# A change to a kernel

A Trainium2 kernel in raw Bass. Each change is traced through the code before it is run; then its result is given, and at the end why.

## The inputs

From the reference program:

~~~python
kernel_name = 'mk_prb_d1_jaxref_r4_49d362'
~~~

The reference program's inputs, by name, type and shape:

~~~text
L0_attn_x: float32 [4, 512, 512]
L0_attn_Win: float32 [2048, 512]
L0_attn_Wconv: float32 [1024, 1, 4]
L0_attn_bconv: float32 [1024]
L0_attn_Wx: float32 [160, 1024]
L0_attn_Wdt: float32 [1024, 128]
L0_attn_bdt: float32 [1024]
L0_attn_Wout: float32 [512, 1024]
L0_attn_A_log: float32 [1024, 16]
L0_attn_D: float32 [1024]
L0_ffn_w_gating: float32 [2, 512, 2048]
L0_ffn_w_linear: float32 [2048, 512]
~~~

## The kernel

This version passes the check below. Parts that the changes do not touch are left out, as marked.

~~~python
from contextlib import ExitStack
import concourse.bass as bass
from concourse import mybir
F32 = mybir.dt.float32
F32R = mybir.dt.float32r
BF16 = mybir.dt.bfloat16
FP8 = mybir.dt.float8e4
U8 = mybir.dt.uint8
ALU = mybir.AluOpType
ACT = mybir.ActivationFunctionType
P = 128
B, L, H = 4, 512, 512
DI, N, TAPS, R = 1024, 16, 4, 128
HID = 2048
T = B * L
HT = H // P
LT = L // P
KU = DI // P
EPS = 1e-5
FP8_MAX = 240.0
Z_CAP = 30.0
C_TAP, C_BCONV, C_BDT, C_D, NCOL = 0, 4, 5, 6, 7
CHUNK = 2048
CHUNKS = (2 * H // P * HID + HID // P * H) // CHUNK
CHUNKS_PER_B = CHUNKS // B
NS = 2
G = N // NS
G_AHEAD = G - 2
G_PER_B = G_AHEAD // (B - 1)
SLOTS = 4
WINS = 4
DTS = 4
EARLY = 5
PRODS = 8
M = N - 1
PROD0_ADDED = 8
BANKS = 2
HIDS = (3, 3, 3, 3, 4)
FFN_UNITS, MOST = len(HIDS), max(HIDS)
FFN, FFN_COPIED = (1, 4, 4, 4, 1), (6, 8, 8, 8, 6)
OUT_B, OUT_B_ADDED = (7, 0, 0, 0), (13, 6, 6, 6)
GATE = (11, 11, 11, 11, 11, 10, 11, 9)
OUT_A = {4: 8, 5: 0, 6: 0, 7: 0}
OUT_A_ADDED = {(4, 15): 0, (5, 5): 1, (6, 5): 2, (7, 5): 3}
LIN = {4: (), 5: ((0, 6),), 6: ((1, 4), (2, 8)), 7: ((3, 5),)}
LIN_MADE = {h: k for k in LIN for h, _ in LIN[k]}
LIN_COPIED = {(5, 13): 0, (6, 11): 1, (6, 15): 2, (7, 12): 3}
BACK = 3
def build(nc, x, xT, win_hs, win_gate, wdt, wx, cols, alog, wffn, wout, outT):
    dram = [nc.dram_tensor(name, shape, dt, kind="Internal").ap() for name, shape, dt in (
        ("xnT_d", [B, P, HT * L], F32), ("xn8_d", [B, P, HT * L], U8), ("unit_d", [B * KU, P, 3 * L], F32),
        ("bc_d", [B, 2 * N, L], F32), ("w8_d", [CHUNKS, P, CHUNK], U8))]
    with ExitStack() as both:
        ident = both.enter_context(nc.sbuf_tensor("ident", [P, P], F32))
        neg_a = both.enter_context(nc.sbuf_tensor("neg_a", [P, KU, N], F32))
        b_head = both.enter_context(nc.sbuf_tensor("b_head", [P, G_AHEAD * NS, L], F32))
        c_head = both.enter_context(nc.sbuf_tensor("c_head", [P, G_AHEAD * NS, L], F32))
        unit = both.enter_context(nc.sbuf_tensor("unit", [P, 2, 3, L], F32))
        b_head_loaded = both.enter_context(nc.semaphore("b_head_loaded"))
        c_loaded = [both.enter_context(nc.semaphore(f"c_loaded{g}")) for g in range(G)]
        unit_loaded = [both.enter_context(nc.semaphore(f"unit_loaded{i}")) for i in range(2)]
        ahead = b_head, c_head, unit, b_head_loaded, c_loaded, unit_loaded
        block_a(nc, x, win_hs, wx, wdt, cols, alog, wffn, ident, neg_a, ahead, dram)
        block_b(nc, xT, win_gate, wout, outT, ident, neg_a, ahead, dram)
def block_a(nc, x, win_hs, wx, wdt, cols, alog, wffn, ident, neg_a, ahead, dram):
    xnT_d, xn8_d, unit_d, bc_d, w8_d = dram
    b_head, c_head, unit, b_head_loaded, c_loaded, unit_loaded = ahead
    with ExitStack() as ctx:
        def sb(name, shape, dt=F32):
            return ctx.enter_context(nc.sbuf_tensor(name, shape, dt))
        def ps(name, shape):
            return ctx.enter_context(nc.psum_tensor(name, shape, F32))
        def sem(name):
            return ctx.enter_context(nc.semaphore(name))
        x_rest = c_head
        stats = sb("stats", [P, LT, 6])
        moments = sb("moments", [P, LT, 2])
        vare, sd, rstd, newton = (sb(n, [P, LT]) for n in ("vare", "sd", "rstd", "newton"))
        xnT = sb("xnT", [P, HT, L])
        xnT_hi = sb("xnT_hi", [P, HT, L], F32R)
        xnT_lo = sb("xnT_lo", [P, HT, L], F32R)
        xn8 = sb("xn8", [P, HT, L], U8)
        cols_sb = sb("cols_sb", [P, KU, NCOL])
        win_rest = sb("win_rest", [P, 2, HT * P])
        unit_rows = unit[:, :, :, :].rearrange("p i w l -> p (i w) l")
        xn = unit_rows[:, 0:LT, :]
        win_sb = [unit_rows[:, LT, :], unit_rows[:, LT + 1, :], win_rest[:, 0, :], win_rest[:, 1, :]]
        win_hi = sb("win_hi", [P, KU, HT * P], F32R)
        win_lo = sb("win_lo", [P, KU, HT * P], F32R)
        wx_hi = sb("wx_hi", [P, KU, R + 2 * N], F32R)
        wx_lo = sb("wx_lo", [P, KU, R + 2 * N], F32R)
        wdt_sb = sb("wdt_sb", [P, DI])
        conv = sb("conv", [P, 2, L])
        hs = sb("hs", [P, KU, L])
        hs_hi = sb("hs_hi", [P, 2, L], F32R)
        hs_lo = sb("hs_lo", [P, 2, L], F32R)
        hsd = sb("hsd", [P, 2, L])
        dtin = sb("dtin", [P, L])
        bc = sb("bc", [2 * N, L])
        soft = sb("soft", [P, 3, L])
        dt_du = sb("dt_du", [P, DTS, 2, L])
        wf = sb("wf", [P, CHUNK])
        wx_sb = wf[:, 0:KU * (R + 2 * N)].rearrange("p (k r) -> p k r", k=KU)
        w8 = sb("w8", [P, CHUNK], U8)
        tp = [ps(f"tp{i}", [P, L]) for i in range(2)]
        proj = [ps(f"proj{i}", [P, L]) for i in range(3)]
        dt_ps = ps("dt_ps", [P, L])
        bc_ps = ps("bc_ps", [P, L])
        z_bank = [ps("z_ps", [P, L]), dt_ps, bc_ps]
        ident_zero, ident_ready = sem("ident_zero"), sem("ident_ready")
        const_loaded, wdt_loaded = sem("const_loaded"), sem("wdt_loaded")
        alog_loaded, neg_a_ready = sem("alog_loaded"), sem("neg_a_ready")
        x_loaded, x_rest_loaded = sem("x_loaded"), sem("x_rest_loaded")
        var_ready, sd_ready = sem("var_ready"), sem("sd_ready")
        xn_ready, xn_used = sem("xn_ready"), sem("xn_used")
        tp_ready, xnT_ready, xnT_stored = sem("tp_ready"), sem("xnT_ready"), sem("xnT_stored")
        xn8_stored = sem("xn8_stored")
        wf_loaded, w8_ready, w8_stored = sem("wf_loaded"), sem("w8_ready"), sem("w8_stored")
        win_loaded, win_split = [sem(f"win_loaded{i}") for i in range(WINS)], sem("win_split")
        win_hi_ready, wx_hi_ready, wx_split = sem("win_hi_ready"), sem("wx_hi_ready"), sem("wx_split")
        lo_ready = sem("lo_ready")
        hs_hi_ready, hs_lo_ready, ssm_summed = sem("hs_hi_ready"), sem("hs_lo_ready"), sem("ssm_summed")
        proj_ready, tap_ready, conv_ready, hs_ready = sem("proj_ready"), sem("tap_ready"), sem("conv_ready"), sem("hs_ready")
        hsd_ready, hsd_stored = sem("hsd_ready"), [sem(f"hsd_stored{i}") for i in range(2)]
        ssm_copied, bc_stored = sem("ssm_copied"), sem("bc_stored")
        dt_mm, z_ready, exp_done, soft_ready = sem("dt_mm"), sem("z_ready"), sem("exp_done"), sem("soft_ready")
        dt_ready, du_ready = sem("dt_ready"), sem("du_ready")
        dt_du_stored = [sem(f"dt_du_stored{i}") for i in range(DTS)]
        dve_done = sem("dve_done")
        waited = sem("waited")
        block = ctx.enter_context(nc.Block())
        def row(tensor, n):
            return tensor[bass.ds(n, 1), :, :].rearrange("o p n -> p (o n)")
        def run_batches(eng, body):
            with eng.Fori(0, B - 1) as b:
                body(b, False)
            body(B - 1, True)
        @block.sync
        def _(sp):
            def wait(semaphore, value):
                sp.wait_ge(semaphore, value)
                sp.sem_inc(waited, 1)
            def load_x(b):
                tiles = x_rest[:, (b - 1) * LT:b * LT, :] if b else xn
                sp.dma_start(tiles, x[b * L:(b + 1) * L, :].rearrange("(t p) h -> p t h", p=P)
                             ).then_inc(x_rest_loaded if b else x_loaded, 16)
            def load_chunk(c):
                sp.dma_start(wf[:, :], row(wffn, c)).then_inc(wf_loaded, 16)
            load_x(0)
            for k in range(KU):
                if k == 2:
                    sp.dma_start(cols_sb[:, :, :], cols).then_inc(const_loaded, 16)
                    load_x(1)
                    sp.dma_start(wx_sb, wx).then_inc(const_loaded, 16)
                if k == WINS:
                    load_x(2)
                    load_x(3)
                    sp.dma_start(neg_a[:, :, :], alog).then_inc(alog_loaded, 16)
                if k >= WINS:
                    sp.wait_ge(win_split, k - WINS + 1)
                sp.dma_start(win_sb[k % WINS], win_hs[:, k, :]).then_inc(win_loaded[k % WINS], 16)
            sp.dma_start(wdt_sb[:, :], wdt).then_inc(wdt_loaded, 16)
            sp.wait_ge(wx_split, 1)
            load_chunk(0)
            def body(b, last):
                def chunk(i):
                    c = b * CHUNKS_PER_B + i
                    wait(w8_ready, c + 1)
                    sp.dma_start(row(w8_d, c), w8[:, :]).then_inc(w8_stored, 16)
                    if not (last and i == CHUNKS_PER_B - 1):
                        load_chunk(c + 1)
                if last:
                    for i in range(2):
                        wait(hsd_stored[i], 16 * (B - 1) * (KU // 2) + 16)
                        wait(dt_du_stored[i], 16 * (B - 1) * (KU // DTS) + 16)
                    wait(win_split, KU)
                    wait(xn_used, B)
                wait(xnT_ready, b * HT + HT + 2)
                sp.dma_start(row(xnT_d, b), xnT[:, :, :].rearrange("p k l -> p (k l)")).then_inc(xnT_stored, 16)
                sp.dma_start(row(xn8_d, b), xn8[:, :, :].rearrange("p k l -> p (k l)")).then_inc(xn8_stored, 16)
                for k in range(KU):
                    if k % 3 == 0:
                        chunk(k // 3)
                    wait(hsd_ready, b * KU + k + 2)
                    sp.dma_start(row(unit_d, b * KU + k)[:, 2 * L:3 * L], hsd[:, k % 2, :]).then_inc(hsd_stored[k % 2], 16)
                    if last and k < G_AHEAD:
                        sp.dma_start(c_head[:, k * NS:(k + 1) * NS, :].rearrange("p n l -> p (n l)"),
                                     bc_d[0:1, N + k * NS:N + (k + 1) * NS, :].rearrange("o n l -> o (n l)").broadcast_to([P, NS * L])
                                     ).then_inc(c_loaded[k], 16)
                    elif last:
                        u = k - G_AHEAD
                        sp.dma_start(unit[:, u, :, :].rearrange("p w l -> p (w l)"), row(unit_d, u)).then_inc(unit_loaded[u], 16)
                wait(ssm_copied, b + 1)
                sp.dma_start(row(bc_d, b), bc[:, :]).then_inc(bc_stored, 16)
                if not last:
                    wait(bc_stored, 32)
                    first, states = b * (G_PER_B * NS), G_PER_B * NS
                    sp.dma_start(b_head[:, bass.ds(first, states), :].rearrange("p n l -> p (n l)"),
                                 bc_d[0:1, bass.ds(first, states), :].rearrange("o n l -> o (n l)").broadcast_to([P, states * L])
                                 ).then_inc(b_head_loaded, 16)
                for k in range(KU):
                    wait(du_ready, b * KU + k + 1 + KU)
                    sp.dma_start(row(unit_d, b * KU + k)[:, 0:2 * L], dt_du[:, k % DTS, :, :].rearrange("p w l -> p (w l)")
                                 ).then_inc(dt_du_stored[k % DTS], 16)
            run_batches(sp, body)
            for stored in (xnT_stored, xn8_stored, bc_stored):
                wait(stored, 16 * B + 16)
            wait(w8_stored, 16 * CHUNKS + 16)
            for stored in hsd_stored:
                wait(stored, 16 * B * (KU // 2) + 16)
            for stored in dt_du_stored:
                wait(stored, 16 * B * (KU // DTS) + 16)
        @block.gpsimd
        def _(pool):
            nc.gpsimd.memset(ident[:, :], 0.0).then_inc(ident_zero, 1)
            pool.wait_ge(ident_zero, 1)
            nc.gpsimd.affine_select(out=ident[:, :], in_=ident[:, :], compare_op=ALU.not_equal, fill=1.0,
                                    base=0, pattern=[[-1, P]], channel_multiplier=1).then_inc(ident_ready, 1)
            for k in range(KU):
                pool.wait_ge(win_hi_ready, k + 1)
                nc.gpsimd.tensor_tensor(win_lo[:, k, :], win_sb[k % WINS], win_hi[:, k, :], ALU.subtract).then_inc(win_split, 1)
                if k == WINS:
                    pool.wait_ge(wx_hi_ready, 1)
                    nc.gpsimd.tensor_tensor(wx_lo[:, :, :], wx_sb, wx_hi[:, :, :], ALU.subtract).then_inc(wx_split, 1)
            def body(b, last):
                for k in range(KU):
                    pool.wait_ge(hs_hi_ready, b * KU + k + 1)
                    pool.wait_ge(ssm_summed, b * KU + k + 1)
                    nc.gpsimd.tensor_tensor(hs_lo[:, k % 2, :], hs[:, k, :], hs_hi[:, k % 2, :], ALU.subtract).then_inc(hs_lo_ready, 1)
                for k in range(KU):
                    pool.wait_ge(dt_ready, b * KU + k + 1 + KU)
                    nc.gpsimd.tensor_tensor(dt_du[:, k % DTS, 1, :], dt_du[:, k % DTS, 0, :], hs[:, k, :], ALU.mult).then_inc(du_ready, 1)
            run_batches(pool, body)
        @block.vector
        def _(dve):
            LN_LINKS, CONV_LINKS = 7, TAPS - 2
            links = [0]
            def link(ins):
                links[0] += 1
                ins.then_inc(dve_done, 1)
                dve.wait_ge(dve_done, links[0])
            def statistics(x_tile):
                for t in range(LT):
                    ins = nc.vector.bn_stats(out=stats[:, t, :], in_=x_tile(t))
                link(ins)
                dve.sem_inc(waited, 1)
                for t in range(LT):
                    ins = nc.vector.bn_aggr(out=moments[:, t, :], in_=stats[:, t, :])
                link(ins)
                nc.vector.tensor_scalar(vare[:, :], moments[:, :, 1], EPS, None, ALU.add).then_inc(var_ready, 1)
            def normalise(b, x_tile):
                dve.wait_ge(sd_ready, b + 1)
                link(nc.vector.reciprocal(rstd[:, :], sd[:, :]))
                link(nc.vector.tensor_tensor(newton[:, :], rstd[:, :], rstd[:, :], ALU.mult))
                link(nc.vector.tensor_tensor(newton[:, :], newton[:, :], vare[:, :], ALU.mult))
                link(nc.vector.tensor_scalar(newton[:, :], newton[:, :], -0.5, 1.5, ALU.mult, ALU.add))
                link(nc.vector.tensor_tensor(rstd[:, :], rstd[:, :], newton[:, :], ALU.mult))
                for t in range(LT):
                    ins = nc.vector.tensor_scalar(xn[:, t, :], x_tile(t), moments[:, t, 0:1], rstd[:, t:t + 1],
                                                  ALU.subtract, ALU.mult)
                ins.then_inc(xn_ready, 1)
            def low_tiles(b, first, last):
                for h in range(first, last):
                    dve.wait_ge(xnT_ready, b * HT + h + 1 + 2)
                    nc.vector.tensor_tensor(xnT_lo[:, h, :], xnT[:, h, :], xnT_hi[:, h, :], ALU.subtract).then_inc(lo_ready, 1)
# ... lines 266 to 275 left out
            def convolve(b, k):
                dve.wait_ge(tap_ready, b * KU + k + 1)
                for back in range(1, TAPS):
                    ins = nc.vector.scalar_tensor_tensor(
                        out=conv[:, k % 2, back:L], in0=proj[k % 3][:, 0:L - back],
                        scalar=cols_sb[:, k, C_TAP + TAPS - 1 - back:C_TAP + TAPS - back],
                        in1=conv[:, k % 2, back:L], op0=ALU.mult, op1=ALU.add)
                    if back < TAPS - 1:
                        link(ins)
                ins.then_inc(conv_ready, 1)
# ... lines 286 to 289 left out
            def body(b, last):
                def next_tile(t):
                    return x_rest[:, bass.ds(b * LT + t, 1), :].rearrange("p o h -> p (o h)")
                links[0] = b * (LN_LINKS + KU * CONV_LINKS) + LN_LINKS + CONV_LINKS
                for k in range(KU):
                    if k > 0:
                        convolve(b, k)
                    if k == 2 and not last:
                        statistics(next_tile)
                    if k == 3 and not last:
                        dve.wait_ge(xn_used, b + 1)
                        normalise(b + 1, next_tile)
                    if k in (1, 4, 7):
                        c = b * CHUNKS_PER_B + k // 3
                        dve.wait_ge(wf_loaded, c * 16 + 16)
                        dve.wait_ge(w8_stored, c * 16 + 16)
                        dve.sem_inc(waited, 1)
                        nc.vector.tensor_scalar(w8[:, :].bitcast(FP8), wf[:, :], FP8_MAX, -FP8_MAX,
                                                ALU.min, ALU.max, saturate=False).then_inc(w8_ready, 1)
                if not last:
                    low_tiles(b + 1, 0, HT - 1)
                def capped(k):
                    dve.wait_ge(dt_mm, b * KU + k + 1)
                    if k >= 3:
                        dve.wait_ge(dt_ready, b * KU + k - 2 + KU)
                    nc.vector.tensor_scalar(soft[:, k % 3, :], z_bank[k % 3][:, :], cols_sb[:, k, C_BDT:C_BDT + 1], Z_CAP,
                                            ALU.add, ALU.min).then_inc(z_ready, 1)
                capped(0)
                capped(1)
                if not last:
                    low_tiles(b + 1, HT - 1, HT)
                for k in range(KU):
                    dve.wait_ge(soft_ready, b * KU + k + 1)
                    dve.wait_ge(dt_du_stored[k % DTS], b * (16 * KU // DTS) + 16 * (k // DTS) + 16)
                    nc.vector.scalar_tensor_tensor(
                        out=dt_du[:, k % DTS, 0, :], in0=z_bank[k % 3][:, :], scalar=cols_sb[:, k, C_BDT:C_BDT + 1],
                        in1=soft[:, k % 3, :], op0=ALU.add, op1=ALU.max).then_inc(dt_ready, 1)
                    if k + 2 < KU:
                        capped(k + 2)
                    if k == KU - 2 and not last:
                        convolve(b + 1, 0)
            run_batches(dve, body)
        @block.scalar
        def _(act):
            def copy_tiles(b, first, last):
                for h in range(first, last):
                    act.wait_ge(tp_ready, b * HT + h + 1)
                    if h == 0:
                        act.wait_ge(xnT_stored, b * 16 + 16)
                        act.wait_ge(xn8_stored, b * 16 + 16)
                    nc.scalar.activation(xnT_hi[:, h, :], tp[h % 2][:, :], ACT.Copy)
                    nc.scalar.activation(xn8[:, h, :].bitcast(FP8), tp[h % 2][:, :], ACT.Copy, saturate=False)
                    nc.scalar.activation(xnT[:, h, :], tp[h % 2][:, :], ACT.Copy).then_inc(xnT_ready, 1)
            def deviation(b):
                act.wait_ge(var_ready, b + 1)
                nc.scalar.activation(sd[:, :], vare[:, :], ACT.Sqrt).then_inc(sd_ready, 1)
            act.sem_inc(xnT_ready, 2)
            act.sem_inc(ssm_summed, 2)
            act.sem_inc(du_ready, KU)
            act.sem_inc(hsd_ready, 1)
            deviation(0)
            copy_tiles(0, 0, HT)
            act.wait_ge(const_loaded, 32)
            nc.scalar.activation(wx_hi[:, :, :], wx_sb, ACT.Copy).then_inc(wx_hi_ready, 1)
            def newest_tap(b, k):
                act.wait_ge(proj_ready, b * KU + k + 1)
                if k >= 2:
                    act.wait_ge(hs_ready, b * KU + k - 1)
                nc.scalar.activation(conv[:, k % 2, :], proj[k % 3][:, :], ACT.Identity,
                                     bias=cols_sb[:, k, C_BCONV:C_BCONV + 1],
                                     scale=cols_sb[:, k, C_TAP + TAPS - 1:C_TAP + TAPS]).then_inc(tap_ready, 1)
            newest_tap(0, 0)
            act.wait_ge(alog_loaded, 16)
            nc.scalar.activation(neg_a[:, :, :], neg_a[:, :, :], ACT.Exp).then_inc(neg_a_ready, 1)
            def body(b, last):
                def silu(k):
                    act.wait_ge(conv_ready, b * KU + k + 1)
                    act.wait_ge(du_ready, b * KU + k + 1)
                    if k == 0:
                        act.wait_ge(hsd_ready, b * KU + 1)
                    nc.scalar.activation(hs[:, k, :], conv[:, k % 2, :], ACT.Silu).then_inc(hs_ready, 1)
                def high_part(k):
                    act.wait_ge(hs_ready, b * KU + k + 1)
                    act.wait_ge(ssm_summed, b * KU + k + 1)
                    nc.scalar.activation(hs_hi[:, k % 2, :], hs[:, k, :], ACT.Copy).then_inc(hs_hi_ready, 1)
                def skip_term(k):
                    act.wait_ge(hs_ready, b * KU + k + 1)
                    act.wait_ge(hsd_stored[k % 2], b * (16 * KU // 2) + 16 * (k // 2) + 16)
                    nc.scalar.activation(hsd[:, k % 2, :], hs[:, k, :], ACT.Copy,
                                         scale=cols_sb[:, k, C_D:C_D + 1]).then_inc(hsd_ready, 1)
                for k in range(1, KU):
                    newest_tap(b, k)
                    silu(k - 1)
                    high_part(k - 1)
                    if k >= 2:
                        skip_term(k - 2)
                    if k == 3 and not last:
                        deviation(b + 1)
                if not last:
                    copy_tiles(b + 1, 0, 1)
                silu(KU - 1)
                high_part(KU - 1)
                skip_term(KU - 2)
                if not last:
                    copy_tiles(b + 1, 1, HT - 1)
                act.wait_ge(ssm_summed, b * KU + KU + 2)
                act.wait_ge(bc_stored, b * 16 + 16)
                nc.scalar.activation(dtin[:, :], dt_ps[:, :], ACT.Copy)
                nc.scalar.activation(bc[:, :], bc_ps[0:2 * N, :], ACT.Copy).then_inc(ssm_copied, 1)
                nc.scalar.preload_act_table_set("natural_log_exp_and_others")
                if not last:
                    copy_tiles(b + 1, HT - 1, HT)
                skip_term(KU - 1)
                for k in range(KU):
                    act.wait_ge(z_ready, b * KU + k + 1)
                    nc.scalar.activation(soft[:, k % 3, :], soft[:, k % 3, :], ACT.Exp).then_inc(exp_done, 1)
                    act.wait_ge(exp_done, b * KU + k + 1)
                    nc.scalar.activation(soft[:, k % 3, :], soft[:, k % 3, :], ACT.Ln, bias=1.0).then_inc(soft_ready, 1)
                    if k == KU - 3 and not last:
                        newest_tap(b + 1, 0)
            run_batches(act, body)
        @block.tensor
        def _(pe):
            def transposes(b, first, last):
                for h in range(first, last):
                    if h == 0:
                        pe.wait_ge(xn_ready, b + 1)
                    pe.wait_ge(xnT_ready, b * HT + h + 1)
                    for t in range(LT):
                        ins = nc.tensor.transpose(tp[h % 2][:, t * P:(t + 1) * P], xn[:, t, h * P:(h + 1) * P], ident[:, :])
                    ins.then_inc(tp_ready, 1)
            def products(bank, hi, lo, high, low, start, stop):
                nc.tensor.matmul(bank, hi, low, start=start, stop=False)
                nc.tensor.matmul(bank, lo, high, start=False, stop=False)
                return nc.tensor.matmul(bank, hi, high, start=False, stop=stop)
            def project(b, k):
                if k >= 3:
                    pe.wait_ge(conv_ready, b * KU + k - 2)
                if k == 0:
                    pe.wait_ge(xnT_ready, b * HT + HT + 2)
                    pe.wait_ge(lo_ready, b * HT + HT)
                pe.wait_ge(win_split, k + 1)
                for h in range(HT):
                    part = slice(h * P, (h + 1) * P)
                    ins = products(proj[k % 3][:, :], win_hi[:, k, part], win_lo[:, k, part], xnT_hi[:, h, :], xnT_lo[:, h, :],
                                   h == 0, h == HT - 1)
                    if k == 0 and h == 0:
                        ins.then_inc(xn_used, 1)
                ins.then_inc(proj_ready, 1)
            for stored in [xnT_stored, xn8_stored, bc_stored, w8_stored] + hsd_stored + dt_du_stored:
                pe.sem_inc(stored, 16)
            pe.wait_ge(ident_ready, 1)
            transposes(0, 0, HT)
            project(0, 0)
            project(0, 1)
            pe.wait_ge(const_loaded, 32)
            pe.wait_ge(wx_split, 1)
            pe.wait_ge(wdt_loaded, 16)
            def body(b, last):
                def ssm_inputs(k):
                    pe.wait_ge(hs_lo_ready, b * KU + k + 1)
                    if k == 0:
                        pe.wait_ge(dt_ready, b * KU + KU)
                    high, low = hs_hi[:, k % 2, :], hs_lo[:, k % 2, :]
                    products(dt_ps[:, :], wx_hi[:, k, 0:R], wx_lo[:, k, 0:R], high, low, k == 0, k == KU - 1)
                    products(bc_ps[0:2 * N, :], wx_hi[:, k, R:], wx_lo[:, k, R:], high, low, k == 0, k == KU - 1
                             ).then_inc(ssm_summed, 1)
                def project_dt(k):
                    if k >= 3:
                        pe.wait_ge(dt_ready, b * KU + k - 2 + KU)
                    nc.tensor.matmul(z_bank[k % 3][:, :], wdt_sb[:, k * P:(k + 1) * P], dtin[:, :],
                                     start=True, stop=True).then_inc(dt_mm, 1)
                for k in range(2, KU):
                    project(b, k)
                    if k >= 3:
                        ssm_inputs(k - 3)
                if not last:
                    transposes(b + 1, 0, 2)
                ssm_inputs(KU - 3)
                ssm_inputs(KU - 2)
                if not last:
                    transposes(b + 1, 2, 3)
                ssm_inputs(KU - 1)
                if not last:
                    transposes(b + 1, 3, 4)
                pe.wait_ge(ssm_copied, b + 1)
                for k in range(KU):
                    project_dt(k)
                    if k in (2, 5) and not last:
                        project(b + 1, k // 3)
            run_batches(pe, body)
def pe_pieces(k):
    pieces = [[] for _ in range(1 + N)]
    def group(first, name, h=0):
        for c in range(4):
            pieces[first + c].append((name, h, c))
    if k < FFN_UNITS:
        for i in range(2 * HIDS[k]):
            pieces[FFN[k] + i].append(("ffn", i, 0))
    if k < HT:
        group(OUT_B[k], "out_b", k)
    else:
        group(OUT_A[k], "out_a", k - HT)
        for h, first in LIN[k]:
            group(first, "lin", h)
    group(GATE[k], "gate")
    return pieces
def bank_plan():
    order = []
    for k in range(KU):
        for pieces in pe_pieces(k):
            order += [(k, name, h) for name, h, c in pieces if c == 0]
    plan = {}
    for n, group in enumerate(order):
        twice = [(g, True, i) for i, g in enumerate(order)] + [(g, False, i) for i, g in enumerate(order[:n])]
        plan[group] = (n % BANKS, [(g, wrapped) for g, wrapped, i in reversed(twice) if i % BANKS == n % BANKS][:3])
    return plan
def block_b(nc, xT, win_gate, wout, outT, ident, neg_a, ahead, dram):
    xnT_d, xn8_d, unit_d, bc_d, w8_d = dram
    b_head, c_head, unit, b_head_loaded, c_loaded, unit_loaded = ahead
    plan = bank_plan()
    with ExitStack() as ctx:
        def sb(name, shape, dt=F32):
            return ctx.enter_context(nc.sbuf_tensor(name, shape, dt))
        def ps(name, shape):
            return ctx.enter_context(nc.psum_tensor(name, shape, F32))
        def sem(name):
            return ctx.enter_context(nc.semaphore(name))
        b_all = [b_head[:, g * NS:(g + 1) * NS, :] for g in range(G_AHEAD)]
        b_all += [sb(f"b_all{g}", [P, NS, L])[:, :, :] for g in range(G_AHEAD, G)]
        c_all = [c_head[:, g * NS:(g + 1) * NS, :] for g in range(G_AHEAD)]
        c_all += [sb(f"c_all{g}", [P, NS, L])[:, :, :] for g in range(G_AHEAD, G)]
        wgate = sb("wgate", [P, 2, HT * P])
        xnT = sb("xnT_b", [P, HT, L])
        xn8 = sb("xn8_b", [P, HT, L], U8)
        wout_sb = sb("wout_sb", [P, KU, H])
        wlin = sb("wlin", [P, HID // P, H], U8)
        wffn = sb("wffn", [P, 2, MOST, HT, 2, P], U8)
        y2 = sb("y2", [P, KU, L])
        sg = sb("sg", [P, L])
        dbu = sb("dbu", [P, SLOTS, L])
        early = sb("early", [P, EARLY, L])
        prod = sb("prod", [P, PRODS, L])
        prod0 = sb("prod0", [P, L])
        gate_bf = sb("gate_bf", [P, MOST, L], BF16)
        up_bf = sb("up_bf", [P, MOST, L], BF16)
        act8 = sb("act8", [P, HID // P, L], U8)
        ffn_bf = sb("ffn_bf", [P, HT, L], BF16)
        ident_bf = sb("ident_bf", [P, P], BF16)
        acc = sb("acc", [P, HT, L])
        y_t = sb("y_t", [P, L])
        da = [ps(f"da{i}", [P, L]) for i in range(SLOTS)]
        yT = [ps(f"yT{i}", [P, L]) for i in range(2)]
        mm = [ps(f"mm{i}", [P, L]) for i in range(BANKS)]
        last_banks = [mm[0], mm[1], da[0], da[1]]
        const_loaded = sem("const_loaded_b")
        b_loaded = [sem(f"b_loaded{g}") for g in range(G)]
        wgate_loaded = [sem(f"wgate_loaded{i}") for i in range(2)]
        wffn_loaded = [sem(f"wffn_loaded{i}") for i in range(2)]
        xnT_loaded, xn8_loaded = sem("xnT_loaded"), sem("xn8_loaded")
        acc_loaded = [sem(f"acc_loaded{h}") for h in range(HT)]
        out_stored = [sem(f"out_stored{h}") for h in range(HT)]
        da_ready, dbu_ready, scanned = sem("da_ready"), sem("dbu_ready"), sem("scanned")
        prod_ready, prod_used = sem("prod_ready"), sem("prod_used")
        prod0_ready, prod0_used = sem("prod0_ready"), sem("prod0_used")
        ident_bf_ready = sem("ident_bf_ready")
        y_t_ready, back_mm, y2_ready = sem("y_t_ready"), sem("back_mm"), sem("y2_ready")
        gate_mm, sg_ready = sem("gate_mm"), sem("sg_ready")
        ffn_mm, ffn_copied, gelu_ready = sem("ffn_mm"), sem("ffn_copied"), sem("gelu_ready")
        act_bf_ready, act8_ready = sem("act_bf_ready"), sem("act8_ready")
        lin_mm, lin_copied = sem("lin_mm"), sem("lin_copied")
        out_a_mm, out_a_added = sem("out_a_mm"), sem("out_a_added")
        out_b_mm, out_b_added = sem("out_b_mm"), sem("out_b_added")
        waited = sem("waited_b")
        block = ctx.enter_context(nc.Block())
        def ffn_groups(b, k):
            return b * (2 * HID // P) + 2 * sum(HIDS[:k])
        def wffn_loads(b, k):
            return b * (16 * sum(HIDS[k % 2::2])) + 16 * sum(HIDS[k % 2:k + 1:2])
        def bank_read(b, k, name, at):
            if name == "ffn":
                return ffn_copied, ffn_groups(b, k) + at + 1
            if name == "gate":
                return sg_ready, b * KU + k + 1
            if name == "out_b":
                return out_b_added, b * HT + k + 1
            return {"lin": lin_copied, "out_a": out_a_added}[name], b * HT + at + 1
        def unit_loads(b, k):
            return b * (16 * KU // 2) + 16 * (k // 2) + 16
        def run_units(eng, body):
            for k in range(HT):
                body(0, k, True)
            with eng.Fori(0, B - 1) as b:
                for k in range(HT, KU):
                    body(b, k, False)
                for k in range(HT):
                    body(b + 1, k, False)
            for k in range(HT, KU):
                body(B - 1, k, False)
        def row(tensor, n):
            return tensor[bass.ds(n, 1), :, :].rearrange("o p n -> p (o n)")
        @block.sync
        def _(sp):
            def wait(semaphore, value):
                sp.wait_ge(semaphore, value)
                sp.sem_inc(waited, 1)
            def load_unit(u, slot):
                sp.dma_start(unit[:, slot, :, :].rearrange("p w l -> p (w l)"), row(unit_d, u)).then_inc(unit_loaded[slot], 16)
            def load_wgate(k):
                sp.dma_start(wgate[:, k % 2, :], win_gate[k]).then_inc(wgate_loaded[k % 2], 16)
            def load_states(b, g, all_, first, loaded):
                src = bc_d[bass.ds(b, 1), first + g * NS:first + (g + 1) * NS, :].rearrange("o n l -> o (n l)")
                sp.dma_start(all_[g][:, :, :].rearrange("p n l -> p (n l)"),
                             src.broadcast_to([P, NS * L])).then_inc(loaded[g], 16)
            def load_wffn(k):
                for j in range(HIDS[k]):
                    tile = sum(HIDS[:k]) + j
                    sp.dma_start(wffn[:, k % 2, j, :, :, :].rearrange("p h s c -> p (h s c)"),
                                 w8_d[tile // 2, :, tile % 2 * (CHUNK // 2):(tile % 2 + 1) * (CHUNK // 2)]).then_inc(wffn_loaded[k % 2], 16)
            def load_xnT(b):
                sp.dma_start(xnT[:, :, :].rearrange("p k l -> p (k l)"), row(xnT_d, b)).then_inc(xnT_loaded, 16)
            def load_xn8(b):
                sp.dma_start(xn8[:, :, :].rearrange("p k l -> p (k l)"), row(xn8_d, b)).then_inc(xn8_loaded, 16)
            def load_acc(b, h):
                sp.dma_start(acc[:, h, :], xT[h * P:(h + 1) * P, bass.ds(b * L, L)]).then_inc(acc_loaded[h], 16)
            def store_out(b, h):
                wait(out_b_added, b * HT + h + 1 + HT)
                sp.dma_start(outT[h * P:(h + 1) * P, bass.ds(b * L, L)], acc[:, h, :]).then_inc(out_stored[h], 16)
            load_xn8(0)
            load_wffn(0)
            load_wgate(0)
            load_xnT(0)
            for g in range(G_AHEAD, G):
                load_states(0, g, b_all, 0, b_loaded)
                load_states(0, g, c_all, N, c_loaded)
            load_wgate(1)
            load_wffn(1)
            sp.dma_start(wlin[:, :, :].rearrange("p (c k) h -> p c (k h)", c=4),
                         w8_d[HID // P // 2:CHUNKS, :, :].rearrange("c p n -> p c n")).then_inc(const_loaded, 16)
            sp.dma_start(wout_sb[:, :, :], wout).then_inc(const_loaded, 16)
            for h in range(HT):
                load_acc(0, h)
            def loads(b, k, opening):
                u = b * KU + k
                last_batch = isinstance(b, int) and not opening
                if not (opening and k == 0) and not (last_batch and k == KU - 1):
                    wait(da_ready, u * N)
                    wait(dbu_ready, u * N)
                    wait(prod_used, u * M - M + PRODS)
                    load_unit(u + 1, (k + 1) % 2)
                    wait(gate_mm, u)
                    load_wgate((k + 1) % KU)
                if k < FFN_UNITS - 1 and not (opening and k == 0):
                    wait(ffn_mm, ffn_groups(b, k))
                    load_wffn(k + 1)
                if k == FFN_UNITS and not last_batch:
                    wait(ffn_mm, ffn_groups(b, k))
                    load_wffn(0)
                    load_xn8(b + 1)
                if k == KU - 1 and not last_batch:
                    for g in range(G):
                        wait(dbu_ready, u * N + (g + 1) * NS)
                        load_states(b + 1, g, b_all, 0, b_loaded)
                        wait(prod_ready, u * M + (g + 1) * NS - 1)
                        if g == 0:
                            wait(prod0_ready, u + 1)
                        load_states(b + 1, g, c_all, N, c_loaded)
                        if g == 4:
                            wait(gate_mm, u + 1)
                            load_xnT(b + 1)
            def outs(b, k):
                store_out(b - 1, k)
                wait(out_stored[k], b * 16)
                load_acc(b, k)
            for k in range(HT):
                loads(0, k, True)
            with sp.Fori(0, B - 1) as b:
                for k in range(HT, KU):
                    loads(b, k, False)
                for k in range(HT):
                    loads(b + 1, k, False)
                    outs(b + 1, k)
            for k in range(HT, KU):
                loads(B - 1, k, False)
            for h in range(HT):
                store_out(B - 1, h)
            for h in range(HT):
                wait(out_stored[h], 16 * B)
        @block.scalar
        def _(act):
            def sum_of(u, k):
                act.wait_ge(prod_used, u * M + M + PRODS - 1)
                nc.scalar.activation(y_t[:, :], yT[k % 2][:, :], ACT.Copy).then_inc(y_t_ready, 1)
            def body(b, k, opening):
                u = b * KU + k
                before = (k - 1) % KU
                first = opening and k == 0
                for n in range(N):
                    if n == EARLY and not first:
                        act.wait_ge(gate_mm, u)
                        if not (opening and k == 1):
# ... lines 691 to 700 left out
                    if n >= EARLY:
                        act.wait_ge(prod_ready, u * M + n - SLOTS)
                    elif not first:
                        act.wait_ge(scanned, u * N - N + n + 1)
                    nc.scalar.activation(da[n % SLOTS][:, :] if n >= EARLY else early[:, n, :], unit[:, k % 2, 0, :], ACT.Exp,
                                         scale=neg_a[:, k, n:n + 1]).then_inc(da_ready, 1)
                    if k < FFN_UNITS and 0 <= n - FFN_COPIED[k] < 2 * HIDS[k]:
                        at = n - FFN_COPIED[k]
                        if at == 0 and not first:
                            act.wait_ge(act8_ready, b * FFN_UNITS + k)
                        act.wait_ge(ffn_mm, ffn_groups(b, k) + at + 1)
# ... lines 712 to 750 left out
        def _(dve):
            def times_c(b, k, n):
                u = b * KU + k
                dve.wait_ge(scanned, u * N + n + 1)
                dve.wait_ge(prod_used, u * M + n)
                if k == 0 and (n == 1 or n % NS == 0):
                    dve.wait_ge(c_loaded[n // NS], b * 16 + 16)
                nc.vector.tensor_tensor(prod[:, n % PRODS, :], da[n % SLOTS][:, :], c_all[n // NS][:, n % NS, :], ALU.mult).then_inc(prod_ready, 1)
            def gated(u, k):
                dve.wait_ge(back_mm, u + 1)
                dve.wait_ge(sg_ready, u + 1)
                nc.vector.tensor_tensor(y2[:, k, :], yT[k % 2][:, :], sg[:, :], ALU.mult).then_inc(y2_ready, 1)
            def add_first_half(b, h):
                dve.wait_ge(acc_loaded[h], b * 16 + 16)
                dve.wait_ge(out_a_mm, b * HT + h + 1)
                nc.vector.tensor_tensor(acc[:, h, :], mm[plan[(HT + h, "out_a", h)][0]][:, :], acc[:, h, :],
                                        ALU.add).then_inc(out_a_added, 1)
            def add_second_half(b, h, bank):
                dve.wait_ge(out_b_mm, b * HT + h + 1)
                dve.wait_ge(out_a_added, b * HT + h + 1)
                nc.vector.tensor_tensor(acc[:, h, :], bank[:, :], acc[:, h, :], ALU.add).then_inc(out_b_added, 1)
            def body(b, k, opening):
                u = b * KU + k
                first = opening and k == 0
                for n in range(N):
                    dve.wait_ge(da_ready, u * N + n + 1)
                    dve.wait_ge(dbu_ready, u * N + n + 1)
                    if n == 0 and not first:
                        dve.wait_ge(prod0_used, u)
                    if 0 < n < SLOTS and not first:
                        dve.wait_ge(prod_ready, u * M + n - SLOTS + 1)
                    state = prod0 if n == 0 else da[n % SLOTS]
# ... lines 783 to 788 left out
                    elif n == 0 and not opening:
                        times_c(b - 1, KU - 1, N - 1)
                    if k < HT and n == OUT_B_ADDED[k] and not opening:
                        add_second_half(b - 1, k, mm[plan[(k, "out_b", k)][0]])
                    if n == 4 and 1 <= k <= FFN_UNITS:
# ... lines 794 to 796 left out
                    if n == 5 and 1 <= k <= FFN_UNITS:
                        dve.wait_ge(act_bf_ready, b * FFN_UNITS + k)
                        dve.sem_inc(waited, 1)
                        nc.vector.tensor_scalar(act8[:, sum(HIDS[:k - 1]):sum(HIDS[:k]), :].bitcast(FP8), gate_bf[:, 0:HIDS[k - 1], :],
                                                FP8_MAX, -FP8_MAX, ALU.min, ALU.max, saturate=False).then_inc(act8_ready, 1)
                    if n == 6 and not first:
                        gated(u - 1, (k - 1) % KU)
                    if (k, n) in OUT_A_ADDED:
# ... lines 805 to 811 left out
        def _(pe):
            def back(u, k):
                pe.wait_ge(y_t_ready, u + 1)
                for t in range(LT):
                    ins = nc.tensor.transpose(yT[k % 2][:, t * P:(t + 1) * P], y_t[:, t * P:(t + 1) * P], ident[:, :])
                ins.then_inc(back_mm, 1)
            def project_out(bank, h, c, first):
                return nc.tensor.matmul(bank[:, :], wout_sb[:, c, h * P:(h + 1) * P], y2[:, c, :],
                                        start=(c == first), stop=(c == KU // 2 - 1))
            def add_ffn(bank, b, h):
                pe.wait_ge(lin_copied, b * HT + h + 1)
                return nc.tensor.matmul(bank[:, :], ident_bf[:, :], ffn_bf[:, h, :], start=False, stop=True)
            def take_bank(b, k, group, opening):
                bank, befores = plan[(k,) + group]
                for i, ((kb, name, at), wrapped) in enumerate(befores):
                    if not (opening and (wrapped or name == "out_b")) and not (i and name == "out_b"):
                        pe.wait_ge(*bank_read(b - 1 if wrapped else b, kb, name, at))
                    if name != "out_b" and not (opening and wrapped):
                        break
                return mm[bank]
# ... lines 832 to 884 left out
            def add_state(k, product, last):
                for t in range(LT):
                    ins = nc.tensor.matmul(yT[k % 2][:, t * P:(t + 1) * P], product[:, t * P:(t + 1) * P], ident[:, :],
                                           start=False, stop=last, is_transpose=True, skip_group_check=True)
                return ins
            def body(b, k, opening):
                u = b * KU + k
                first = opening and k == 0
                before, *after = pe_pieces(k)
                for piece in before:
# ... lines 895 to 898 left out
                for t in range(LT):
                    nc.tensor.matmul(yT[k % 2][:, t * P:(t + 1) * P], unit[:, k % 2, 2, t * P:(t + 1) * P], ident[:, :],
                                     start=(t == 0), stop=False, is_transpose=True, skip_group_check=True)
                for n, pieces in enumerate(after):
                    if n > 0:
                        pe.wait_ge(prod_ready, u * M + n)
                        add_state(k, prod[:, n % PRODS, :], n == N - 1).then_inc(prod_used, 1)
                    if n == PROD0_ADDED:
                        pe.wait_ge(prod0_ready, u + 1)
                        add_state(k, prod0, False).then_inc(prod0_used, 1)
                    if n == BACK and not first:
                        back(u - 1, (k - 1) % KU)
                    for piece in pieces:
                        beside(b, k, piece, opening)
            pe.sem_inc(prod_used, PRODS - 1)
# ... lines 914 to 916 left out
            def begin(h):
                for c in range(KU // 2, KU - 1):
                    project_out(last_banks[h], h, c, KU // 2)
# ... lines 920 to 933 left out
def kernel(L0_attn_x, L0_attn_Win, L0_attn_Wconv, L0_attn_bconv, L0_attn_Wx, L0_attn_Wdt, L0_attn_bdt,
# ... lines 935 to 959 left out
    args = [nc.dram_tensor(name, a.shape, mybir.dt.from_np(a.dtype), kind="ExternalInput").ap() for name, a in arrays.items()]
    outT = nc.dram_tensor("out", (H, T), F32, kind="ExternalOutput").ap()
# ... lines 962 to 965 left out
~~~

## The check

Each version is built for the chip and then run in the instruction-level simulator with its race detector on. The run must end, and the outputs must be finite and agree with the reference within bounds. A version can fail by a data race, a semaphore race, a deadlock, NaN or inf, wrong values, a read of memory that it has not written, or a refusal by the build. The simulator fills memory that was never written with NaN and refuses most reads of bytes that still belong to an earlier tile.

## Change 1, to the kernel above

~~~diff
--- before.py
+++ after.py
@@ -37,10 +37,10 @@
 BANKS = 2
 HIDS = (3, 3, 3, 3, 4)
 FFN_UNITS, MOST = len(HIDS), max(HIDS)
-FFN, FFN_COPIED = (1, 4, 4, 4, 1), (6, 8, 8, 8, 6)
+FFN, FFN_COPIED = (3, 4, 4, 4, 3), (8, 8, 8, 8, 8)
 OUT_B, OUT_B_ADDED = (7, 0, 0, 0), (13, 6, 6, 6)
-GATE = (11, 11, 11, 11, 11, 10, 11, 9)
-OUT_A = {4: 8, 5: 0, 6: 0, 7: 0}
+GATE = (11, 10, 10, 10, 11, 10, 11, 9)
+OUT_A = {4: 8, 5: -3, 6: -3, 7: -3}
 OUT_A_ADDED = {(4, 15): 0, (5, 5): 1, (6, 5): 2, (7, 5): 3}
 LIN = {4: (), 5: ((0, 6),), 6: ((1, 4), (2, 8)), 7: ((3, 5),)}
 LIN_MADE = {h: k for k in LIN for h, _ in LIN[k]}
@@ -482,7 +482,7 @@
     pieces = [[] for _ in range(1 + N)]
     def group(first, name, h=0):
         for c in range(4):
-            pieces[first + c].append((name, h, c))
+            pieces[max(first + c, 0)].append((name, h, c))
     if k < FFN_UNITS:
         for i in range(2 * HIDS[k]):
             pieces[FFN[k] + i].append(("ffn", i, 0))
~~~

### Trace

1. The diff, hunk by hunk.
- `FFN` moves the ffn pieces of units 0 and 4 from index 1 to index 3.
- `FFN_COPIED` moves the ScalarE copies of those units from n = 6 to n = 8.
- `GATE` moves from 11 to 10 for k = 1, 2, 3.
- `OUT_A` for k = 5, 6, 7 becomes -3, and `max(first + c, 0)` puts all four matmuls in `pieces[0]`.
- The lists feed `bank_plan`, so banks `mm[0]`/`mm[1]` and waits on `ffn_copied`, `sg_ready`, `out_b_added` and `out_a_added` are touched. No tensor, shape or semaphore is new.

2. Copies in range? The copy test is `0 <= n - FFN_COPIED[k] < 2 * HIDS[k]`. Unit 0 copies at n = 8..13. Unit 4 has 8 copies at n = 8..15, and N = 16, so all eight occur.

3. Unit 0 order. ffn i sits at index 3 + i, so f4 is at 7 and f5 at 8. out_b is at 7..10 and gate at 11..14. ffn is appended first, so the groups are f0 f1 f2 f3 f4 out_b f5 gate, on banks 0 1 0 1 0 1 0 1. Does f5 fall on the open out_b bank? No, out_b holds bank 1 and f5 takes bank 0.

4. Unit 0 gate now follows out_b on bank 1. Index 11 is n = 10 in PE's loop, since `before, *after` removes index 0. PE waits there for `out_b_added`, which VectorE gives at n = 13. By then out_b has finished at index 10. PE has used products 1..10, so `prod_used` is at u*M + 7 + 10 = u*M + 17, and `times_c` up to product 12 needs only u*M + 12. ScalarE at n = 13 needs `prod_ready` u*M + 9. On the printed lines this wait is met.
In the opening unit no out_b is issued; `take_bank` skips it and goes on to f3, three entries being kept.

5. Early ffn pieces of unit 0. f2 at n = 4 waits for the copy of f0 at ScalarE n = 8, which needs `prod_ready` u*M + 4. PE has used 4 products, so `prod_used` reaches u*M + 11. f5 at n = 7 waits for the f4 copy at n = 12, which needs `prod_ready` u*M + 8 against `prod_used` u*M + 14. Both are met.

6. Units 1, 2, 3: out_b at 0..3, ffn at 4..9, gate at 10. Eight groups each, order out_b f0..f5 gate, as before the change. Gate at n = 9 takes bank 1 after f4, copied at n = 12, which needs `prod_ready` u*M + 8. `GATE` = 10 closes cleanly. Four units of 8 groups make 32, so unit 4 starts on bank 0.

7. Unit 4: `HIDS[4]` = 4 gives 8 ffn groups at indices 3..10. out_a (h = 0) is at 8, 9, 10, 11, and gate at 11..14. Group numbers:
- f0..f4 are 32..36 and f5 (index 8) is 37.
- out_a (index 8) is 38, bank 0.
- f6 (index 9) is 39, bank 1.
- f7 (index 10) is 40, bank 0.
- gate is 41, bank 1.
With the old `FFN` = 1, f7 sat at index 8 ahead of out_a, so no ffn began inside the out_a group.

8. What must f7 wait for? Its first entry in `befores` is group 38, out_a, not wrapped. `take_bank` therefore runs `pe.wait_ge(*bank_read(...))` with `out_a_added`, b*HT + 1. The caller `beside` is left out; `take_bank` is the printed guard for a group's bank, and every ffn piece has c = 0.

9. Can that wait be met? `OUT_A_ADDED` has (4, 15): 0, so VectorE runs `add_first_half(b, 0)`, which waits `out_a_mm` >= b*HT + 1 before `.then_inc(out_a_added, 1)`. The out_a group completes with its c = 3 matmul at index 11, after f7 at index 10 on the same in-order PE queue. At the wait even c = 2 is unissued, because ffn is appended first in `pieces[10]`. For b = 0, PE waits for `out_a_added` >= 1, VectorE waits for `out_a_mm` >= 1, and PE must pass f7 to give it. The cycle is closed.

10. Would the data be safe without the wait? The Trainium skill's PSUM page says a first matmul's flag clears the whole bank on the quadrants written, so f7 would also spoil the open sum. The wait is the first obstacle.

11. Units 5, 6, 7: out_a at index 0 reads `y2` of c = 0..3, last written by `gated` at n = 6 of unit 4. Unit 5's out_a is group 42, bank 0, after f7 (40). No second fault appears here.

12. Weighing: the opening units 0..3 should run, then unit 4 of batch 0 should stop PE at f7 on every schedule. The remaining uncertainty is the unseen body of `beside`. The forecast is a deadlock.

Verdict before the run: it deadlocks (chance of passing: 3 in 100).

### Result

The version deadlocked.

~~~text
DeadlockException: Deadlock detected!
simulate(): machine quiescent with 9 timeline(s) still parked — deadlock:
  Core 0: DVE waits for PE, PE waits for DVE.
  The program has branches, so an instruction said to be still to come may never run.
  Core 0: DVE is stuck at I-5162 (TensorTensor, kernel.py:766): out_a_mm (Sem206) is 0 and must be >= 1. PE I-7598 (Matmult, kernel.py:819) would add 1, but comes 11 instructions after I-7585, where PE is stuck; 7 more instructions would add to it.
  Core 0: PE is stuck at I-7585 (EventSemaphore, just before kernel.py:846): out_a_added (Sem207) is 0 and must be >= 1. DVE I-5162 (TensorTensor, kernel.py:766) would add 1, but DVE is stuck at it; 7 more instructions would add to it.
  Core 0: PL is stuck at I-3926 (TensorTensor, kernel.py:742): scanned (Sem188) is 80 and must be >= 81. DVE I-4972 (TensorScalarPtr, kernel.py:783) adds 1 on each pass of its loop, and DVE is stuck in that loop at I-5162; 191 more instructions would add to it.
  Core 0: SP is stuck at I-1991 (EventSemaphore, just before kernel.py:599): gate_mm (Sem197) is 4 and must be >= 5. PE I-7627 (Matmult, kernel.py:858) would add 1, but comes 32 instructions after I-7585, where PE is stuck; 11 more instructions would add to it.
  Core 0: ACT is stuck at I-2782 (Acti
~~~

## Trying a fix

Step 9 found it. PE I-7585 is f7's wait for `out_a_added` >= 1, DVE I-5162 is `add_first_half` waiting for `out_a_mm` >= 1, and PE I-7598, eleven instructions later, is the c = 3 matmul. `OUT_A[4]` must start no earlier than f7's index 10.

~~~diff
--- before.py
+++ after.py
@@ -41,5 +41,5 @@
 OUT_B, OUT_B_ADDED = (7, 0, 0, 0), (13, 6, 6, 6)
 GATE = (11, 10, 10, 10, 11, 10, 11, 9)
-OUT_A = {4: 8, 5: -3, 6: -3, 7: -3}
+OUT_A = {4: 10, 5: -3, 6: -3, 7: -3}
 OUT_A_ADDED = {(4, 15): 0, (5, 5): 1, (6, 5): 2, (7, 5): 3}
 LIN = {4: (), 5: ((0, 6),), 6: ((1, 4), (2, 8)), 7: ((3, 5),)}
~~~

With `OUT_A[4]` = 10, f7 precedes out_a in `pieces[10]`: f7 takes bank 1, out_a bank 0. Out_a waits for f6's copy at n = 14, needing product 10, and gate for f7's at n = 15, needing product 11; `prod_used` permits both. Out_a ends at index 13, after product 12, likely made before VectorE's n = 15 addition. Later groups keep their banks. The left-out ScalarE and PE lines, and a fault the first stop hid, remain the risk. Chance of passing: 88 in 100.

The patched version passed the check.

The run confirms that starting unit 4's out_a at index 10 ends the deadlock and that no second fault shows in the simulator; the patched version was not run on a chip. It cures the fault by group order and leaves `take_bank` as it is: f7 now waits for f5's copy, no longer for `out_a_added`. It gives up two indices of lead before the addition at n = 15. "must start no earlier" holds only while `FFN[4]` stays 3; `FFN[4]` = 1 would put f7 at index 8, ahead of out_a. That product 12 comes before that addition rests on left-out lines, as "likely" says.

## Why change 1 failed

The deciding rule comes from the code: `take_bank` lets a group start only after the bank's previous group has been read, so that group's last matmul has to come earlier on PE's queue. Before the change f7, appended ahead of out_a at index 8, protected these lines. A chip would hang too: the debugging page of the Trainium skill lists unsatisfiable semaphore waits as a hang cause.

The trace in hindsight. Steps 7 to 9 decided it and hold. `gate_mm` at 4 fits units 0 to 3 having run, as step 12 expected; `scanned` at 80 is 5 times 16, so VectorE had also made all sixteen scans of unit 4 before it stuck at n = 15. Step 8 leaned on `take_bank` because `beside` is left out; the stuck wait settles that doubt. Step 10's spoiled sum was conditional on a missing wait and is not run; the patched version does not have it, since f7 again precedes out_a. The early out_a of units 5 to 7, the later ffn pieces of units 0 and 4 and the `GATE` values of 10 remain in the patched version and passed with it.

To carry over. When a schedule table moves pieces of rotating-bank groups, recount the group order and check that no later group on a bank starts before the earlier one has issued its last matmul, since the bank wait then depends on instructions behind it on the same queue.
